# A change to a kernel

A Trainium2 kernel in Tile for eight cores. Each change is traced through the code before it is run; then its result is given, and at the end why.

## The inputs

From the reference program:

~~~python
kernel_name = 'mk_recurrent_d2_jaxref_r8_68408b'
~~~

The reference program's inputs, by name, type and shape, before any split over the cores:

~~~text
L0_attn_x: bfloat16 [1, 2048, 128]
L0_attn_kernel: bfloat16 [3, 16, 128, 64]
L0_attn_WO: bfloat16 [1, 1024, 128]
L0_ffn_W1: bfloat16 [512, 128]
L0_ffn_b1: bfloat16 [512]
L0_ffn_W2: bfloat16 [128, 512]
L0_ffn_b2: bfloat16 [128]
L1_attn_qkv_w: bfloat16 [3072, 128]
L1_attn_out_w: bfloat16 [128, 1024]
L1_attn_bias_p: bfloat16 [16, 1, 1]
L1_attn_bias_a: bfloat16 [16, 1, 1]
L1_attn_rope_freqs: bfloat16 [32]
L1_ffn_Wr: bfloat16 [128, 8]
L1_ffn_br: bfloat16 [8]
L1_ffn_ln_g: bfloat16 [128]
L1_ffn_ln_b: bfloat16 [128]
L1_ffn_W1: bfloat16 [8, 128, 512]
L1_ffn_b1: bfloat16 [8, 512]
L1_ffn_W2: bfloat16 [8, 512, 128]
L1_ffn_b2: bfloat16 [8, 128]
~~~

## The kernel

This version passes the check below.

~~~python
import math
import concourse.bass as bass
from concourse import mybir
F32 = mybir.dt.float32
BF = mybir.dt.bfloat16
HF = mybir.dt.float16
I32 = mybir.dt.int32
AF = mybir.ActivationFunctionType
OP = mybir.AluOpType
AX = mybir.AxisListType
EPS = 1e-5
TWO_PI = 2.0 * math.pi
C1 = 6.28125
C2 = TWO_PI - C1
MAGIC = 12582912.0
PI_LO = 3.1415925
NCH = 4
GROUPS = [list(range(8))]
def input_shard_spec():
    cores = ("core_a", "core_b", "hbm")
    return {
        "L0_attn_kernel": (None, cores, None, None),
        "L1_attn_bias_p": (cores, None, None),
        "L1_attn_bias_a": (cores, None, None),
    }
SLOT = 0.93
BIAS_SHIFT = 50.0
R_RANGE = ((1e-8, 1.0), (1e-30, 1e-8))
class Plan:
    def __init__(self):
        self.now = 0.0
        self.clock = {"V": 0.0, "A": 0.0, "G": 0.0}
        self.ready = 0.0
        self.main = True
        self.last = 0.0
    def op(self, eng, cost):
        start = self.now + (0.05 if self.main else 0.65)
        if eng == "A" and not self.main:
            start = self.now + SLOT
            self.now += cost
        self.clock[eng] = max(self.clock[eng], start) + cost
        if not self.main:
            self.after(self.clock[eng])
    def after(self, t):
        self.ready = max(self.ready, t)
class Paced:
    def __init__(self, eng, name, plan):
        self._e, self._n, self._p = eng, name, plan
    def __getattr__(self, attr):
        fn = getattr(self._e, attr)
        def call(*args, **kw):
            size = 1
            for ap in list(args[:1]) + [kw.get(k) for k in ("out", "in_", "in0")]:
                shape = getattr(ap, "shape", None)
                if shape is not None:
                    size = max(size, math.prod(shape[1:]))
            per = {"V": 0.001, "A": 0.00085, "G": 0.002 if attr == "tensor_tensor" else 0.0012}[self._n]
            base = {"V": 0.13, "A": 0.2, "G": 0.1 if attr == "tensor_tensor" else 0.3}[self._n]
            self._p.op(self._n, kw.pop("est", base + per * size))
            return fn(*args, **kw)
        return call
def kernel(tc, ins, outs):
    nc = tc.nc
    out = outs[0]
    x_in = ins["L0_attn_x"]
    plan = Plan()
    V, A, G, PE = Paced(nc.vector, "V", plan), Paced(nc.scalar, "A", plan), Paced(nc.gpsimd, "G", plan), nc.tensor
    ldram = nc.dram_tensor("log_rows", [2, 4096], F32)
    fdram = nc.dram_tensor("bias_rows", [2, 4096], BF)
    from contextlib import ExitStack
    outer = ExitStack()
    with outer:
        sb = outer.enter_context(tc.sbuf_pool(name="sb", bufs=1))
        es = outer.enter_context(ExitStack())
        wk = es.enter_context(tc.sbuf_pool(name="wk", bufs=2))
        ep = es.enter_context(tc.sbuf_pool(name="ep", bufs=4))
        ps_s = es.enter_context(tc.tile_pool(name="ps_s", bufs=2, space=bass.MemoryType.PSUM))
        ps_a = es.enter_context(tc.tile_pool(name="ps_a", bufs=1, space=bass.MemoryType.PSUM))
        ps_m = es.enter_context(tc.tile_pool(name="ps_m", bufs=1, space=bass.MemoryType.PSUM))
        es.enter_context(tc.manual_schedule())
        def T(shape, dt, name):
            return sb.tile(shape, dt, name=name)
        def misc(dt=F32, track="b"):
            if dt != F32:
                return ps_m.tile([128, 1024], dt, name="misc_h" + track, tag="misc" + track)
            return ps_m.tile([128, 512], F32, name="misc" + track, tag="misc" + track)
        xt = [T([128, 4, 128], BF, f"xt{c}") for c in range(NCH)]
        w0 = T([128, 3, 2, 64], BF, "w0")
        prow = T([1, 4], BF, "prow")
        frow = T([1, 32], BF, "frow")
        def load_x(c):
            nc.sync.dma_start(
                out=xt[c][:], in_=x_in[0, c * 512 : (c + 1) * 512, :].rearrange("(p a) d -> p a d", a=4)
            )
        load_x(0)
        nc.sync.dma_start(out=w0[:], in_=ins["L0_attn_kernel"][:].rearrange("c h m d -> m c h d"))
        load_x(1)
        nc.scalar.dma_start(out=prow[:, 0:2], in_=ins["L1_attn_bias_p"][:].rearrange("h a b -> (a b) h"))
        nc.scalar.dma_start(out=prow[:, 2:4], in_=ins["L1_attn_bias_a"][:].rearrange("h a b -> (a b) h"))
        load_x(2)
        load_x(3)
        nc.scalar.dma_start(out=frow[:], in_=ins["L1_attn_rope_freqs"][:].rearrange("(o f) -> o f", o=1))
        A.preload_act_table_set("natural_log_exp_and_others")
        w1n = T([128, 4, 128], BF, "w1n")
        nc.sync.dma_start(out=w1n[:], in_=ins["L0_ffn_W1"][:].rearrange("(ft p) e -> p ft e", p=128))
        w2n = T([128, 512], BF, "w2n")
        nc.sync.dma_start(out=w2n[:], in_=ins["L0_ffn_W2"][:, :])
        fb1 = T([1, 512], BF, "fb1")
        nc.sync.dma_start(out=fb1[:], in_=ins["L0_ffn_b1"][:].rearrange("(o f) -> o f", o=1))
        fb2 = T([1, 128], BF, "fb2")
        nc.sync.dma_start(out=fb2[:], in_=ins["L0_ffn_b2"][:].rearrange("(o f) -> o f", o=1))
        pid = nc.sync.partition_id()
        xo = T([128, 2, 128], BF, "xo")
        for c in range(NCH):
            nc.sync.dma_start(
                out=xo[64 * (c % 2) : 64 * (c % 2) + 64, c // 2, :], in_=x_in[0, bass.ds(pid * 64 + c * 512, 64), :]
            )
        qw = T([128, 3, 128], BF, "qw")
        for s in range(3):
            nc.sync.dma_start(out=qw[:, s, :], in_=ins["L1_attn_qkv_w"][bass.ds(pid * 128 + s * 1024, 128), :])
        wo0 = T([128, 8, 128], BF, "wo0")
        wo_v = ins["L0_attn_WO"][0].rearrange("(d r hl) m -> hl d r m", r=8, hl=2)
        for hl in range(2):
            nc.sync.dma_start(out=wo0[hl * 64 : (hl + 1) * 64, :, :], in_=wo_v[hl])
        ow = T([128, 1024], BF, "ow")
        nc.sync.dma_start(out=ow[:], in_=ins["L1_attn_out_w"][:, :])
        wr = T([128, 8], BF, "wr")
        nc.sync.dma_start(out=wr[:], in_=ins["L1_ffn_Wr"][:, :])
        br = T([1, 8], BF, "br")
        nc.sync.dma_start(out=br[:], in_=ins["L1_ffn_br"][:].rearrange("(o f) -> o f", o=1))
        gb = T([1, 256], BF, "gb")
        nc.sync.dma_start(out=gb[:, 0:128], in_=ins["L1_ffn_ln_g"][:].rearrange("(o f) -> o f", o=1))
        nc.sync.dma_start(out=gb[:, 128:256], in_=ins["L1_ffn_ln_b"][:].rearrange("(o f) -> o f", o=1))
        mw1 = T([128, 8, 512], BF, "mw1")
        nc.sync.dma_start(out=mw1[:], in_=ins["L1_ffn_W1"][:].rearrange("e d f -> d e f"))
        mb1 = T([8, 512], BF, "mb1")
        nc.sync.dma_start(out=mb1[:], in_=ins["L1_ffn_b1"][:, :])
        mw2 = T([128, 4, 8, 128], BF, "mw2")
        for ft in range(4):
            nc.sync.dma_start(
                out=mw2[:, ft], in_=ins["L1_ffn_W2"][:, ft * 128 : (ft + 1) * 128, :].rearrange("e p d -> p e d")
            )
        mb2 = T([8, 128], BF, "mb2")
        nc.sync.dma_start(out=mb2[:], in_=ins["L1_ffn_b2"][:, :])
        identb = T([128, 128], BF, "identb")
        identh = T([128, 128], HF, "identh")
        identf = T([128, 128], F32, "identf")
        half = T([128, 16], F32, "half")
        onesb = T([1, 256], BF, "onesb")
        onesh = T([1, 256], HF, "onesh")
        onesf = T([1, 128], F32, "onesf")
        allone = T([128, 128], BF, "allone")
        V.memset(allone[:], 1.0)
        V.memset(identb[:], 0.0)
        V.memset(onesb[:], 1.0)
        V.memset(half[:], -0.5)
        epst = T([128, 1], F32, "epst")
        V.memset(epst[:], EPS)
        shift = T([128, 1], F32, "shift")
        V.memset(shift[:], BIAS_SHIFT)
        V.memset(onesh[:], 1.0)
        V.memset(onesf[:], 1.0)
        G.affine_select(out=identb[:], in_=identb[:], pattern=[[-1, 128]], base=0, channel_multiplier=1,
                        compare_op=OP.not_equal, fill=1.0)
        dist_i = T([128, 32], I32, "dist_i")
        G.iota(dist_i[:], pattern=[[1, 32]], base=-2047, channel_multiplier=32)
        posa_i = T([128, 96], I32, "posa_i")
        G.iota(posa_i[:, 0:32], pattern=[[64, 32]], base=0, channel_multiplier=0)
        G.iota(posa_i[:, 32:96], pattern=[[1, 64]], base=0, channel_multiplier=0)
        iota8_i = T([128, 8], I32, "iota8_i")
        G.iota(iota8_i[:], pattern=[[1, 8]], base=0, channel_multiplier=0)
        warm = misc(F32, "a")
        for _ in range(4):
            PE.matmul(warm[:], lhsT=allone[:], rhs=allone[:].unsqueeze(1).to_broadcast([128, 4, 128]), start=True, stop=True)
        V.tensor_copy(out=identh[:], in_=identb[:])
        dist = T([128, 32], F32, "dist")
        dist_f = T([128, 32], F32, "dist_f")
        V.tensor_copy(out=dist_f[:], in_=dist_i[:])
        V.scalar_tensor_tensor(out=dist[:], in0=dist_f[:], scalar=-1.0, in1=dist_f[:], op0=OP.mult, op1=OP.max)
        pab = T([128, 8], F32, "pab")
        kb = T([128, 2, 32], F32, "kb")
        frw = T([128, 2, 32], BF, "frw")
        frow4 = T([1, 4, 32], BF, "frow4")
        ang = T([128, 96], F32, "ang")
        rk = T([128, 2, 96], F32, "rk")
        rr = T([128, 2, 96], F32, "rr")
        sc_t = T([128, 2, 96], F32, "sc_t")
        def params():
            V.tensor_copy(out=frow4[:], in_=frow[:].unsqueeze(1).to_broadcast([1, 4, 32]))
            pm = misc()
            PE.matmul(pm[:, 0:4], lhsT=onesb[:, 0:128], rhs=prow[:], start=True, stop=True)
            PE.matmul(pm[:, 4:5], lhsT=frow4[:].rearrange("o a f -> o (a f)"), rhs=onesb[:, 0:1], start=True, stop=True)
            V.tensor_copy(out=pab[:, 4:5], in_=pm[:, 4:5])
            V.tensor_scalar(out=pab[:, 0:4], in0=pm[:, 0:4], scalar1=0.01, scalar2=None, op0=OP.max)
            V.tensor_scalar(out=pab[:, 0:2], in0=pab[:, 0:2], scalar1=-1.0, scalar2=None, op0=OP.mult)
            for h in range(2):
                A.activation(kb[:, h, :], dist[:], AF.Ln, scale=pab[:, 2 + h : 3 + h], bias=1.0)
            for h in range(2):
                A.activation(frw[:, h, :], kb[:, h, :], AF.Exp, scale=pab[:, h : h + 1], bias=shift[:, 0:1])
            for h in range(2):
                nc.sync.dma_start(out=fdram[h].rearrange("(p j) -> p j", j=32), in_=frw[:, h, :])
            for h in range(2):
                nc.sync.dma_start(out=TB[:, h, :], in_=bass.AP(fdram, h * 4096, [[1, 128], [1, 3968]]))
        def angles():
            V.tensor_scalar(out=ang[:], in0=posa_i[:], scalar1=pab[:, 4:5], scalar2=None, op0=OP.mult)
            for k in range(2):
                V.tensor_scalar(out=rk[:, k], in0=ang[:], scalar1=1.0 / TWO_PI, scalar2=0.25 * k, op0=OP.mult, op1=OP.add)
            V.tensor_scalar(out=rk[:], in0=rk[:], scalar1=MAGIC, scalar2=None, op0=OP.add)
            V.tensor_scalar(out=rk[:], in0=rk[:], scalar1=MAGIC, scalar2=None, op0=OP.subtract)
            angb = ang[:].unsqueeze(1).to_broadcast([128, 2, 96])
            V.scalar_tensor_tensor(out=rr[:], in0=rk[:], scalar=-C1, in1=angb, op0=OP.mult, op1=OP.add)
            V.scalar_tensor_tensor(out=rr[:], in0=rk[:], scalar=-C2, in1=rr[:], op0=OP.mult, op1=OP.add)
            V.tensor_scalar(out=rr[:, 1], in0=rr[:, 1], scalar1=math.pi / 2, scalar2=None, op0=OP.add)
            V.tensor_scalar(out=rr[:], in0=rr[:], scalar1=PI_LO, scalar2=-PI_LO, op0=OP.min, op1=OP.max)
        TB = T([128, 2, 3968], BF, "TB")
        xnT = T([128, 2048], HF, "xnT")
        Q0 = T([128, 2048], HF, "Q0")
        K0 = T([128, 2048], HF, "K0")
        V0 = T([128, 16, 2, 65], HF, "V0")
        Q1 = T([128, 2048], BF, "Q1")
        K1 = T([128, 2048], BF, "K1")
        V1 = T([128, 16, 2, 65], BF, "V1")
        def rstd_of(var, n, tag):
            ve = wk.tile([128, n], F32, name="ve_" + tag)
            V.tensor_scalar(out=ve[:], in0=var, scalar1=EPS, scalar2=None, op0=OP.add)
            rs = wk.tile([128, n], F32, name="rs_" + tag)
            G.tensor_tensor(out=rs[:], in0=ve[:], in1=half[:, 0:n], op=OP.pow, est=0.3 + 0.17 * n)
            return rs
        mv0 = T([128, 16, 2], F32, "mv0")
        rs0 = T([128, 16], F32, "rs0")
        nm0 = T([128, 4], F32, "nm0")
        ln0 = T([128, 16], F32, "ln0")
        def l0_stats(c):
            sts = [wk.tile([128, 6], F32, name="st0", bufs=5) for _ in range(4)]
            for a in range(4):
                V.bn_stats(out=sts[a][:], in_=xt[c][:, a, :])
            for a in range(4):
                V.bn_aggr(out=mv0[:, 4 * c + a, :], in_=sts[a][:])
        def l0_rstd(c0, c1):
            cs = slice(4 * c0, 4 * c1)
            A.activation(ln0[:, cs], mv0[:, cs, 1], AF.Ln, bias=epst[:, 0:1])
            A.activation(rs0[:, cs], ln0[:, cs], AF.Exp, scale=-0.5)
        def l0_norm(c):
            xn = wk.tile([128, 4, 128], HF, name="xn0")
            for a in range(4):
                V.tensor_scalar(out=xn[:, a, :], in0=xt[c][:, a, :], scalar1=mv0[:, 4 * c + a, 0:1],
                                scalar2=rs0[:, 4 * c + a : 4 * c + a + 1], op0=OP.subtract, op1=OP.mult)
            return xn
        def l0_t(c, xn):
            cs = slice(c * 512, (c + 1) * 512)
            pt = misc(HF, "a")
            for a in range(4):
                PE.transpose(pt[:, a * 128 : (a + 1) * 128], xn[:, a, :], identh[:])
            ev = A.copy if c == 0 else V.tensor_copy
            ev(out=xnT[:, cs].rearrange("d (p a) -> d p a", a=4),
               in_=pt[:, 0:512].rearrange("d (a p) -> d p a", a=4))
        def l0_proj(c, which, track, ev):
            cs = slice(c * 512, (c + 1) * 512)
            p = misc(F32, track)
            PE.matmul(p[:], lhsT=w0[:, which], rhs=xnT[:, cs], start=True, stop=True)
            ev(out=(Q0, K0)[which][:, cs], in_=p[:])
        def l0_v(c, track):
            pv = misc(F32, track)
            for a in range(4):
                PE.matmul(pv[:, a * 128 : (a + 1) * 128], lhsT=xnT[:, c * 512 + a * 128 : c * 512 + (a + 1) * 128],
                          rhs=w0[:, 2], start=True, stop=True)
            V.tensor_copy(out=V0[:, 4 * c : 4 * c + 4, :, 0:64],
                          in_=pv[:].rearrange("t (a h d) -> t a h d", a=4, h=2))
        def ternary():
            srcs = (w1n[:].rearrange("p f e -> p (f e)"), w2n[:])
            ab = wk.tile([128, 2], F32, name="tern_ab")
            for i in range(2):
                V.tensor_reduce(out=ab[:, i : i + 1], in_=srcs[i], axis=AX.X, op=OP.add, apply_absolute_value=True)
            yield
            abh = wk.tile([128, 3, 2], BF, name="tern_abh")
            tmp = wk.tile([128, 2, 2], F32, name="tern_tmp")
            V.tensor_copy(out=abh[:, 0], in_=ab[:])
            V.tensor_sub(out=tmp[:, 0], in0=ab[:], in1=abh[:, 0])
            V.tensor_copy(out=abh[:, 1], in_=tmp[:, 0])
            V.tensor_sub(out=tmp[:, 1], in0=tmp[:, 0], in1=abh[:, 1])
            V.tensor_copy(out=abh[:, 2], in_=tmp[:, 1])
            yield
            pt = misc()
            for k in range(3):
                PE.matmul(pt[:, 0:2], lhsT=allone[:], rhs=abh[:, k], start=(k == 0), stop=(k == 2))
            th = wk.tile([128, 2, 2], F32, name="tern_th")
            V.tensor_scalar(out=th[:, 0], in0=pt[:, 0:2], scalar1=1.0 / 65536.0, scalar2=1e-8, op0=OP.mult, op1=OP.max)
            V.tensor_scalar(out=th[:, 1], in0=th[:, 0], scalar1=-0.5, scalar2=None, op0=OP.mult)
            V.tensor_scalar(out=th[:, 0], in0=th[:, 0], scalar1=0.5, scalar2=None, op0=OP.mult)
            for i, wT in enumerate((w1T, w2T)):
                neg = wk.tile([128, 512], BF, name="tern_neg")
                pos = wk.tile([128, 512], BF, name="tern_pos")
                V.tensor_scalar(out=neg[:], in0=srcs[i], scalar1=th[:, 1, i : i + 1], scalar2=None, op0=OP.is_lt, est=0.3)
                V.tensor_scalar(out=pos[:], in0=srcs[i], scalar1=th[:, 0, i : i + 1], scalar2=None, op0=OP.is_gt, est=0.3)
                V.tensor_sub(out=pos[:], in0=pos[:], in1=neg[:], est=0.35)
                yield
                pw = misc(BF)
                for k in range(4):
                    PE.transpose(pw[:, k * 128 : (k + 1) * 128], pos[:, k * 128 : (k + 1) * 128], identb[:])
                V.tensor_copy(out=wT[:], in_=pw[:, 0:512].rearrange("e (k f) -> e k f", k=4))
                yield
        g0 = T([128, 2, 128], F32, "g0")
        def silu_into(dst, z):
            th = wk.tile([128, 128], F32, name="silu_t")
            A.activation(th[:], z, AF.Tanh, scale=0.5)
            V.tensor_scalar(out=th[:], in0=th[:], scalar1=0.5, scalar2=0.5, op0=OP.mult, op1=OP.add)
            V.tensor_mul(out=dst, in0=th[:], in1=z)
        w1T = T([128, 4, 128], BF, "w1T")
        w2T = T([128, 4, 128], BF, "w2T")
        def ffn0():
            mv = wk.tile([128, 2, 2], F32, name="mvo")
            for b in range(2):
                st = wk.tile([128, 6], F32, name="sto")
                V.bn_stats(out=st[:], in_=xo[:, b, :])
                V.bn_aggr(out=mv[:, b, :], in_=st[:])
            rs = rstd_of(mv[:, :, 1], 2, "own")
            yield
            xno = wk.tile([128, 2, 128], HF, name="xno")
            for b in range(2):
                V.tensor_scalar(out=xno[:, b, :], in0=xo[:, b, :], scalar1=mv[:, b, 0:1], scalar2=rs[:, b : b + 1],
                                op0=OP.subtract, op1=OP.mult)
            yield
            pt = misc(HF)
            for b in range(2):
                PE.transpose(pt[:, b * 128 : (b + 1) * 128], xno[:, b, :], identh[:])
            xoT = T([128, 256], HF, "xoT")
            V.tensor_copy(out=xoT[:], in_=pt[:, 0:256])
            yield
            yield from ternary()
            hp = T([128, 4, 256], F32, "hp")
            for k in range(2):
                ph = misc()
                for j in range(2):
                    f = 2 * k + j
                    PE.matmul(ph[:, j * 256 : (j + 1) * 256], lhsT=w1T[:, f, :], rhs=xoT[:], start=True, stop=False)
                    PE.matmul(ph[:, j * 256 : (j + 1) * 256], lhsT=fb1[:, f * 128 : (f + 1) * 128], rhs=onesh[:],
                              start=False, stop=True)
                V.tensor_copy(out=hp[:, 2 * k : 2 * k + 2, :], in_=ph[:].rearrange("p (j t) -> p j t", j=2))
                yield
            yield
            hT = T([128, 4, 256], HF, "hT")
            yield from need("ang")
            A.activation(sc_t[:], rr[:], AF.Sin)
            flags.add("sin")
            A.activation(hT[:], hp[:], AF.Gelu)
            A.preload_act_table_set("exp_and_others")
            yield
            for b in range(2):
                py = misc()
                for f in range(4):
                    PE.matmul(py[:, 0:128], lhsT=hT[:, f, b * 128 : (b + 1) * 128], rhs=w2T[:, f, :], start=(f == 0), stop=False)
                PE.matmul(py[:, 0:128], lhsT=onesh[:, 0:128], rhs=fb2[:], start=False, stop=True)
                z = wk.tile([128, 128], F32, name="z0")
                V.tensor_copy(out=z[:], in_=py[:, 0:128])
                yield
                silu_into(g0[:, b, :], z[:])
                yield
        qwT = T([128, 3, 128], BF, "qwT")
        qwTs = T([128, 2, 128], BF, "qwTs")
        owT = T([128, 8, 128], BF, "owT")
        wrf = T([128, 8], F32, "wrf")
        brf = T([1, 8], F32, "brf")
        gcol = T([128, 2], F32, "gcol")
        iota8 = T([128, 8], F32, "iota8")
        sel = T([8, 8, 128], BF, "sel")
        Cc = T([128, 2048], F32, "Cc")
        Ss = T([128, 2048], F32, "Ss")
        def l1_weights():
            pt = misc(BF)
            for s in range(3):
                PE.transpose(pt[:, s * 128 : (s + 1) * 128], qw[:, s, :], identb[:])
            V.tensor_copy(out=qwT[:], in_=pt[:, 0:384].rearrange("m (s f) -> m s f", s=3))
            v4 = pt[:, 0:256].rearrange("m (s h two d) -> m (s h) two d", s=2, h=2, two=2)
            o4 = qwTs[:].rearrange("m s (h two d) -> m (s h) two d", h=2, two=2)
            V.tensor_copy(out=o4[:, :, 0, :], in_=v4[:, :, 1, :])
            V.tensor_copy(out=o4[:, :, 1, :], in_=v4[:, :, 0, :])
            yield
            for k in range(2):
                pt = misc(BF)
                for j in range(4):
                    PE.transpose(pt[:, j * 128 : (j + 1) * 128], ow[:, (4 * k + j) * 128 : (4 * k + j + 1) * 128], identb[:])
                V.tensor_copy(out=owT[:, 4 * k : 4 * k + 4, :], in_=pt[:, 0:512].rearrange("f (j m) -> f j m", j=4))
                yield
            V.tensor_copy(out=wrf[:], in_=wr[:])
            V.tensor_copy(out=brf[:], in_=br[:])
            pg = misc()
            for k in range(2):
                PE.matmul(pg[:, k : k + 1], lhsT=gb[:, k * 128 : (k + 1) * 128], rhs=onesb[:, 0:1], start=True, stop=True)
            V.tensor_copy(out=gcol[:], in_=pg[:, 0:2])
            yield
            V.tensor_copy(out=iota8[:], in_=iota8_i[:])
            V.tensor_copy(out=identf[:], in_=identb[:])
            V.tensor_copy(out=sel[:], in_=identb[0:8, 0:8].unsqueeze(2).to_broadcast([8, 8, 128]))
        ssin = T([128, 96], F32, "ssin")
        def rope_prep():
            for q in range(4):
                V.tensor_scalar(out=ssin[q * 32 : (q + 1) * 32], in0=sc_t[q * 32 : (q + 1) * 32, 0], scalar1=(-1.0, 1.0)[q % 2],
                                scalar2=None, op0=OP.mult)
        def rope_tables(c):
            ca = sc_t[:, 1, 8 * c : 8 * c + 8].unsqueeze(2).to_broadcast([128, 8, 64])
            sa = sc_t[:, 0, 8 * c : 8 * c + 8].unsqueeze(2).to_broadcast([128, 8, 64])
            ssa = ssin[:, 8 * c : 8 * c + 8].unsqueeze(2).to_broadcast([128, 8, 64])
            cb = sc_t[:, 1, 32:96].unsqueeze(1).to_broadcast([128, 8, 64])
            sb_ = sc_t[:, 0, 32:96].unsqueeze(1).to_broadcast([128, 8, 64])
            ssb = ssin[:, 32:96].unsqueeze(1).to_broadcast([128, 8, 64])
            cs = slice(c * 512, (c + 1) * 512)
            t1 = wk.tile([128, 8, 64], F32, name="rt1")
            cv = Cc[:, cs].rearrange("p (a b) -> p a b", a=8)
            sv = Ss[:, cs].rearrange("p (a b) -> p a b", a=8)
            G.tensor_tensor(out=cv, in0=ca, in1=cb, op=OP.mult)
            G.tensor_tensor(out=t1[:], in0=sa, in1=sb_, op=OP.mult)
            G.tensor_tensor(out=cv, in0=cv, in1=t1[:], op=OP.subtract)
            yield
            t2 = wk.tile([128, 8, 64], F32, name="rt2")
            G.tensor_tensor(out=sv, in0=ssa, in1=cb, op=OP.mult)
            G.tensor_tensor(out=t2[:], in0=ca, in1=ssb, op=OP.mult)
            G.tensor_tensor(out=sv, in0=sv, in1=t2[:], op=OP.add)
            yield
        accs = [None, None]
        Rall = T([128, 8, 2, 4], F32, "Rall")
        def score(u):
            L, qc, t = u
            Qm, Km = (Q0, K0) if L == 0 else (Q1, K1)
            s = ps_s.tile([128, 2, 512], F32, name="score")
            for h in range(2):
                hp = slice(h * 64, (h + 1) * 64)
                PE.matmul(s[:, h, :], lhsT=Km[hp, t * 128 : (t + 1) * 128], rhs=Qm[hp, qc * 512 : (qc + 1) * 512],
                          start=True, stop=True)
            return s
        def expo(u, s):
            L = u[0]
            e = ep.tile([128, 2, 512], HF if L == 0 else BF, name=f"e{L}", tag="e", bufs=5)
            A.activation(e[:], s[:], AF.Exp, scale=(1.0 / 65536.0 if L == 0 else 0.125), est=0.0)
            return e
        def on_pool(u):
            return u[0] == 1 and u[1] > 0 and u[2] in (1, 4, 7, 10)
        def biased(u, e):
            L, qc, t = u
            if L == 0:
                return e
            e2 = ep.tile([128, 2, 512], BF, name="em", bufs=6)
            x0 = qc * 512 - t * 128 + 1920
            W = G if on_pool(u) else V
            W.tensor_tensor(out=e2[:], in0=e[:], in1=TB[:, :, x0 : x0 + 512], op=OP.mult, est=2.1 if on_pool(u) else 0.61)
            return e2
        simple = [False]
        part = T([128, 2, 4, 65], F32, "part")
        def save_part():
            for h in range(2):
                V.tensor_copy(out=part[:, h], in_=accs[h][:])
        def av(u, e):
            L, qc, t = u
            Vm = V0 if L == 0 else V1
            split = L == 1 and qc == 0 and not simple[0]
            first, last = t == 0 or (split and t == 12), t == 15 or (split and t == 11)
            if first:
                accs[0] = ps_a.tile([128, 4, 65], F32, name="acc0")
                accs[1] = ps_a.tile([128, 4, 65], F32, name="acc1")
            for h in range(2):
                for qt in range(4):
                    PE.matmul(accs[h][:, qt, :], lhsT=e[:, h, qt * 128 : (qt + 1) * 128], rhs=Vm[:, t, h, :],
                              start=(first and qt == 0), stop=(last and qt == 3))
        sent_at = {}
        def finish(L, qc):
            dt, ident = (HF, identh) if L == 0 else (BF, identb)
            on = wk.tile([128, 4, 128], dt, name=f"on{L}")
            num = accs
            if L == 1 and qc == 0 and not simple[0]:
                num = [part[:, h] for h in range(2)]
                for h in range(2):
                    V.tensor_tensor(out=part[:, h], in0=accs[h][:], in1=part[:, h], op=OP.add)
            for h in range(2):
                V.reciprocal(out=Rall[:, 4 * L + qc, h, :], in_=num[h][:, :, 64])
            for h in range(2):
                R = Rall[:, 4 * L + qc, h, :]
                V.tensor_tensor(out=on[:, :, h * 64 : (h + 1) * 64], in0=num[h][:, :, 0:64],
                                in1=R.unsqueeze(2).to_broadcast([128, 4, 64]), op=OP.mult)
            yield
            pt = misc(dt, "a")
            for qt in range(4):
                PE.transpose(pt[:, qt * 128 : (qt + 1) * 128], on[:, qt, :], ident[:])
            os_ = wk.tile([128, 8, 64], dt, name=f"osend{L}")
            V.tensor_copy(out=os_[:], in_=pt[:, 0:512].rearrange("f (r i) -> f r i", r=8))
            a2a(orecv[L][qc], os_)
            sent_at[L, qc] = plan.ready
        orecv = [[T([128, 8, 64], HF if L == 0 else BF, f"or{L}{c}") for c in range(NCH)] for L in range(2)]
        xg = [T([128, 8, 64], BF, f"xg{c}") for c in range(NCH)]
        fin = [T([64, 8, 128], BF, f"fin{c}") for c in range(NCH)]
        okr = T([128, 8, 2], BF, "okr")
        data = [t[:] for t in orecv[0] + orecv[1] + xg + fin]
        cc = es.enter_context(tc.collective(replica_groups=GROUPS, shared_outs=data + [okr[:]], sems=17))
        sem_i = [0]
        def send(dst, src, **kw):
            s = cc.sems[sem_i[0]]
            sem_i[0] += 1
            inc = cc.remote_dma_broadcast_einops(dst[:], src, remote_sem=s, **kw)
            cc.wait_inc(s, inc, acquire=[dst[:]])
            plan.after(max(plan.clock["G"], plan.clock["V"]) + 1.7)
        def a2a(dst, src):
            send(dst, src[:], rearrange="R p S f -> S p R f")
        def ag(dst, src):
            send(dst, src, repeat="R p f -> S p R f")
        x1 = T([128, 2, 128], F32, "x1")
        xn1 = T([128, 2, 128], F32, "xn1")
        mv1 = T([128, 2, 2], F32, "mv1")
        rs1 = T([128, 2], F32, "rs1")
        xn1T = T([128, 2, 128], F32, "xn1T")
        g1 = T([128, 2, 128], F32, "g1")
        def bank(L, c):
            return "b" if L == 0 and c in (1, 2) else "a"
        def out_proj(L, c):
            o = 64 * (c % 2)
            w = wo0 if L == 0 else owT
            pp = misc(F32, bank(L, c))
            for r in range(8):
                PE.matmul(pp[o : o + 64, 0:128], lhsT=orecv[L][c][:, r, :], rhs=w[:, r, :], start=(r == 0), stop=(r == 7))
            return pp[o : o + 64, 0:128]
        def combine0(c):
            b, rows = c // 2, slice(64 * (c % 2), 64 * (c % 2) + 64)
            pp = out_proj(0, c)
            t = wk.tile([128, 128], F32, name="cmb")
            V.tensor_mul(out=t[rows], in0=pp, in1=g0[rows, b, :])
            V.tensor_add(out=x1[rows, b, :], in0=t[rows], in1=xo[rows, b, :])
            st = wk.tile([128, 6], F32, name="st1")
            V.bn_stats(out=st[rows], in_=x1[rows, b, :])
            V.bn_aggr(out=mv1[rows, b, :], in_=st[rows])
            ve = wk.tile([128, 1], F32, name="ve1")
            V.tensor_scalar(out=ve[rows], in0=mv1[rows, b, 1:2], scalar1=EPS, scalar2=None, op0=OP.add)
            G.tensor_tensor(out=rs1[rows, b : b + 1], in0=ve[rows], in1=half[rows, 0:1], op=OP.pow, est=0.5)
            yield
            V.tensor_scalar(out=xn1[rows, b, :], in0=x1[rows, b, :], scalar1=mv1[rows, b, 0:1],
                            scalar2=rs1[rows, b : b + 1], op0=OP.subtract, op1=OP.mult)
            yield
            pt = misc(F32, bank(0, c))
            PE.transpose(pt[:, 0:64], xn1[rows, b, :], identf[rows, rows])
            xs = wk.tile([128, 64], BF, name="xs")
            V.tensor_copy(out=xs[:], in_=pt[:, 0:64])
            ag(xg[c], xs[:])
            V.tensor_copy(out=xn1T[:, b, rows], in_=pt[:, 0:64])
        def l1_proj(c):
            cs = slice(c * 512, (c + 1) * 512)
            xr = xg[c][:].rearrange("d r i -> d (r i)")
            xv = wk.tile([128, 4, 128], BF, name="xv")
            G.tensor_copy(out=xv[:], in_=xr.rearrange("d (a p) -> d a p", p=128)[:, :, ::-1])
            def qk(s, dst):
                p1 = misc(F32, bank(0, c))
                PE.matmul(p1[:], lhsT=qwT[:, s, :], rhs=xr, start=True, stop=True)
                m1 = wk.tile([128, 512], BF, name="m1")
                V.tensor_tensor(out=m1[:], in0=p1[:], in1=Cc[:, cs], op=OP.mult)
                yield
                p2 = misc(F32, bank(0, c))
                PE.matmul(p2[:], lhsT=qwTs[:, s, :], rhs=xr, start=True, stop=True)
                m2 = wk.tile([128, 512], BF, name="m2")
                V.tensor_tensor(out=m2[:], in0=p2[:], in1=Ss[:, cs], op=OP.mult)
                dv = dst[:, cs].rearrange("f (a p) -> f a p", p=128)
                W = G if c in (1, 2) or s == 0 else V
                W.tensor_tensor(out=(dv[:, :, ::-1] if s == 1 else dv), in0=m1[:].rearrange("f (a p) -> f a p", p=128),
                                in1=m2[:].rearrange("f (a p) -> f a p", p=128), op=OP.add)
                yield
            yield from qk(1, K1)
            pv = misc(F32, bank(0, c))
            for a in range(4):
                PE.matmul(pv[:, a * 128 : (a + 1) * 128], lhsT=xv[:, a, :], rhs=qwT[:, 2, :], start=True, stop=True)
            V.tensor_copy(out=V1[:, 4 * c : 4 * c + 4, :, 0:64],
                          in_=pv[:].rearrange("t (a h d) -> t a h d", a=4, h=2))
            yield
            flags.add(("kv", 1, c))
            yield from qk(0, Q1)
            flags.add(("q", 1, c))
        def moe(b):
            pl = misc()
            PE.matmul(pl[:, 0:8], lhsT=xn1T[:, b, :], rhs=wrf[:], start=True, stop=False)
            PE.matmul(pl[:, 0:8], lhsT=onesf[:], rhs=brf[:], start=False, stop=True)
            lg = wk.tile([128, 8], F32, name="lg")
            V.tensor_copy(out=lg[:], in_=pl[:, 0:8])
            mx = wk.tile([128, 4], F32, name="mx")
            V.reduce_max(out=mx[:, 0:1], in_=lg[:], axis=AX.X)
            V.tensor_scalar(out=mx[:, 1:2], in0=mx[:, 0:1], scalar1=-1.0, scalar2=None, op0=OP.mult)
            yield
            ex = wk.tile([128, 8], F32, name="ex")
            A.activation(ex[:], lg[:], AF.Exp, bias=mx[:, 1:2])
            yield
            V.reduce_sum(out=mx[:, 2:3], in_=ex[:], axis=AX.X)
            gate = wk.tile([128, 1], F32, name="gate")
            V.reciprocal(out=gate[:], in_=mx[:, 2:3])
            yield
            eq = wk.tile([128, 8], F32, name="eq")
            V.tensor_scalar(out=eq[:], in0=lg[:], scalar1=mx[:, 0:1], scalar2=None, op0=OP.is_equal)
            V.scalar_tensor_tensor(out=eq[:], in0=eq[:], scalar=-8.0, in1=iota8[:], op0=OP.mult, op1=OP.add)
            V.tensor_reduce(out=mx[:, 3:4], in_=eq[:], axis=AX.X, op=OP.min)
            oh = wk.tile([128, 8], F32, name="oh")
            V.tensor_scalar(out=oh[:], in0=eq[:], scalar1=mx[:, 3:4], scalar2=None, op0=OP.is_equal)
            yield
            ohb = wk.tile([128, 8], BF, name="ohb")
            V.tensor_copy(out=ohb[:], in_=oh[:])
            yield
            po = misc(BF)
            PE.transpose(po[0:8, 0:128], ohb[:], identb[:])
            ohT = wk.tile([8, 128], BF, name="ohT")
            V.tensor_copy(out=ohT[:], in_=po[0:8, 0:128])
            v2 = wk.tile([128, 2], F32, name="v2")
            V.tensor_mul(out=v2[:, 0:1], in0=rs1[:, b : b + 1], in1=rs1[:, b : b + 1])
            V.tensor_mul(out=v2[:, 0:1], in0=v2[:, 0:1], in1=mv1[:, b, 1:2])
            V.tensor_scalar(out=v2[:, 0:1], in0=v2[:, 0:1], scalar1=EPS, scalar2=None, op0=OP.add)
            G.tensor_tensor(out=v2[:, 1:2], in0=v2[:, 0:1], in1=half[:, 0:1], op=OP.pow, est=0.5)
            yield
            xb = wk.tile([128, 128], BF, name="xb")
            V.tensor_scalar(out=xb[:], in0=xn1[:, b, :], scalar1=v2[:, 1:2], scalar2=None, op0=OP.mult)
            yield
            pt = misc(BF)
            PE.transpose(pt[:, 0:128], xb[:], identb[:])
            xl = wk.tile([128, 128], BF, name="xl")
            V.tensor_scalar(out=xl[:], in0=pt[:, 0:128], scalar1=gcol[:, 0:1], scalar2=gcol[:, 1:2], op0=OP.mult, op1=OP.add)
            yield
            xm = wk.tile([128, 8, 128], BF, name="xm")
            for k in range(2):
                pb = misc()
                for j in range(4):
                    PE.matmul(pb[:, j * 128 : (j + 1) * 128], lhsT=sel[:, 4 * k + j, :], rhs=ohT[:], start=True, stop=True)
                V.tensor_tensor(out=xm[:, 4 * k : 4 * k + 4, :], in0=pb[:].rearrange("p (j t) -> p j t", j=4),
                                in1=xl[:].unsqueeze(1).to_broadcast([128, 4, 128]), op=OP.mult)
                yield
            yield
            ph = misc()
            for f in range(4):
                fs = slice(f * 128, (f + 1) * 128)
                for e in range(8):
                    PE.matmul(ph[:, fs], lhsT=mw1[:, e, fs], rhs=xm[:, e, :], start=(e == 0), stop=False)
                PE.matmul(ph[:, fs], lhsT=mb1[:, fs], rhs=ohT[:], start=False, stop=True)
                yield
            hr = wk.tile([128, 4, 128], BF, name="hr")
            V.tensor_scalar(out=hr[:], in0=ph[:].rearrange("p (f t) -> p f t", f=4), scalar1=0.0, scalar2=None, op0=OP.max)
            yield
            ya = wk.tile([128, 128], F32, name="ya")
            for k in range(2):
                py = misc()
                for f in range(4):
                    PE.matmul(py[:], lhsT=hr[:, f, :], rhs=mw2[:, f, 4 * k : 4 * k + 4, :], start=(f == 0), stop=(f == 3))
                for j in range(4):
                    e = 4 * k + j
                    if e == 0:
                        V.tensor_scalar(out=ya[:], in0=py[:, 0:128], scalar1=oh[:, 0:1], scalar2=None, op0=OP.mult)
                    else:
                        V.scalar_tensor_tensor(out=ya[:], in0=py[:, j * 128 : (j + 1) * 128], scalar=oh[:, e : e + 1],
                                               in1=ya[:], op0=OP.mult, op1=OP.add)
                    if j % 2:
                        yield
            yield
            pb2 = misc()
            PE.matmul(pb2[:, 0:128], lhsT=ohT[:], rhs=mb2[:], start=True, stop=True)
            V.tensor_add(out=ya[:], in0=ya[:], in1=pb2[:, 0:128])
            yield
            V.tensor_scalar(out=ya[:], in0=ya[:], scalar1=gate[:], scalar2=None, op0=OP.mult)
            yield
            silu_into(g1[:, b, :], ya[:])
        def combine1(c):
            b, rows = c // 2, slice(64 * (c % 2), 64 * (c % 2) + 64)
            pp = out_proj(1, c)
            t = wk.tile([128, 128], F32, name="cmb")
            V.tensor_mul(out=t[rows], in0=pp, in1=g1[rows, b, :])
            xf = wk.tile([64, 128], BF, name="xf")
            V.tensor_add(out=t[rows], in0=t[rows], in1=x1[rows, b, :])
            V.tensor_copy(out=xf[:], in_=t[rows])
            ag(fin[c], xf[:])
            yield
            nc.sync.dma_start(out=out[0, c * 512 : (c + 1) * 512, :].rearrange("(r i) d -> i r d", r=8), in_=fin[c][:])
        G.memset(V0[:, :, :, 64:65], 1.0)
        l0_stats(0)
        l0_rstd(0, 1)
        xn_c = l0_norm(0)
        l0_t(0, xn_c)
        l0_stats(1)
        l0_rstd(1, 2)
        l0_proj(0, 0, "a", V.tensor_copy)
        l0_proj(0, 1, "b", A.copy)
        xn_1 = l0_norm(1)
        def prologue_rest():
            xn = xn_1
            for c in range(1, NCH):
                l0_t(c, xn)
                yield
                l0_proj(c, 1, "a", A.copy if c == 1 else V.tensor_copy)
                l0_v(c, "b")
                flags.add(("kv", 0, c))
                if c == 1:
                    l0_stats(2)
                    l0_rstd(2, 3)
                    xn = l0_norm(2)
                if c == 2:
                    l0_stats(3)
                    l0_rstd(3, 4)
                    xn = l0_norm(3)
                yield
            l0_proj(1, 0, "a", V.tensor_copy)
            flags.add(("q", 0, 1))
            yield
            params()
            yield
            angles()
            flags.add("ang")
            yield
            for c in range(2, NCH):
                l0_proj(c, 0, "a", V.tensor_copy)
                flags.add(("q", 0, c))
                yield
        def pool_work():
            G.memset(V1[:, :, :, 64:65], 1.0)
            yield from need("sin")
            rope_prep()
            for qc in range(NCH):
                yield from rope_tables(qc)
                flags.add(("rope", qc))
        flags = set()
        def need(*names):
            while not flags.issuperset(names):
                yield
        def mark(name, gen):
            yield from gen
            flags.add(name)
        def waits(n):
            for _ in range(n):
                yield
        def chain0(c):
            yield from need(("sent", 0, c))
            plan.after(sent_at[0, c])
            yield
            yield from need("ffn0", "w1")
            yield from combine0(c)
            flags.add(("x1", c))
            yield
            yield from need("w1", ("rope", c))
            yield from l1_proj(c)
        def chain1(c):
            yield from need(("sent", 1, c))
            plan.after(sent_at[1, c])
            yield
            yield from need(("moe", c // 2))
            yield from combine1(c)
        def moe_after(b):
            yield from need(("x1", 2 * b), ("x1", 2 * b + 1))
            yield from moe(b)
            flags.add(("moe", b))
        flags.update({("kv", 0, 0), ("q", 0, 0)})
        units = [(0, qc, t) for qc in range(NCH) for t in range(16)]
        units += [(1, 0, t) for t in range(12)] + [(1, 1, t) for t in range(16)] + [(1, 0, t) for t in range(12, 16)]
        units += [(1, qc, t) for qc in range(2, NCH) for t in range(16)]
        tracks = {"f": [], "d": [], "a": [], "b": [], "c": []}
        def pump(force=False):
            plan.main = False
            moved = False
            for name, q in tracks.items():
                while q:
                    if force and moved and name in "bc":
                        break
                    if not force and (q[0][1] > plan.now + 0.75 or (name != "f" and plan.clock["V"] > plan.now + (1.7 if n < 64 else 1.3))):
                        break
                    plan.ready = 0.0
                    try:
                        next(q[0][0])
                        q[0][1] = plan.ready
                        moved = moved or plan.ready > 0.0
                        if force and name != "c":
                            plan.last = plan.ready
                        break
                    except StopIteration:
                        r = plan.ready
                        q.pop(0)
                        if q:
                            q[0][1] = max(q[0][1], r)
            plan.main = True
        def spawn(track, gen, ready=0.0):
            tracks[track].append([gen, ready])
        l0_v(0, "a")
        spawn("a", prologue_rest())
        pend = []
        hold = 0
        sc_next = score(units[0])
        prev = None
        n = 0
        while n < len(units) or pend or prev:
            if n < len(units):
                s_cur = sc_next
                if n + 1 < len(units):
                    L, qc, t = units[n + 1]
                    k = 0
                    while not flags.issuperset({("kv", L, t // 4), ("q", L, qc)}):
                        pump(True)
                        plan.now = max(plan.now, plan.last - 0.65)
                        k += 1
                        assert k < 200
                    if k:
                        print("late unit", units[n + 1], k)
                    sc_next = score(units[n + 1])
                e = expo(units[n], s_cur)
                cur = (n, units[n], e)
            else:
                cur = None
            if prev:
                pend.append((prev[0], prev[1], biased(prev[1], prev[2])))
            prev = cur
            done = 0
            while pend and done < 2 and not hold:
                for j, (k, u, e2) in enumerate(pend):
                    lag = 4 if on_pool(u) else 2 if u[0] == 1 else 1
                    if (k + lag <= n or n >= len(units)) and (j == 0 or (u[2] not in (0, 15) and u[1] == pend[0][1][1])) \
                            and (u[2] != 15 or j == 0):
                        break
                else:
                    break
                if j and pend[0][1][2] == 0:
                    break
                pend.pop(j)
                av(u, e2)
                done += 1
                if u == (1, 0, 11):
                    save_part()
                    hold = 2
                    break
                if u[2] == 15:
                    f = finish(u[0], u[1])
                    plan.main = False
                    next(f)
                    plan.main = True
                    spawn("f", mark(("sent", u[0], u[1]), f), plan.clock["V"])
                    spawn("d" if u[:2] == (0, 2) else bank(u[0], u[1]), (chain0 if u[0] == 0 else chain1)(u[1]))
                    hold = 2
                    break
            if hold:
                hold -= 1
            if n == 12:
                spawn("c", pool_work())
            if n == 3:
                spawn("b", mark("ffn0", ffn0()))
                spawn("b", mark("w1", l1_weights()))
            if n == 40:
                spawn("b", moe_after(0))
            if n == 80:
                spawn("b", moe_after(1))
            pump()
            n += 1
            plan.now += SLOT
        def safe_flags():
            ok = wk.tile([128, 2, 32], F32, name="ok")
            r = Rall[:].rearrange("p (l c) h q -> p l (c h q)", l=2)
            for l in range(2):
                V.tensor_scalar(out=ok[:, l], in0=r[:, l], scalar1=R_RANGE[l][0], scalar2=None, op0=OP.is_ge)
                V.scalar_tensor_tensor(out=ok[:, l], in0=r[:, l], scalar=R_RANGE[l][1], in1=ok[:, l], op0=OP.is_le, op1=OP.mult)
            okp = wk.tile([128, 4], F32, name="okp")
            V.tensor_reduce(out=okp[:, 0:1], in_=ok[:].rearrange("p l c -> p (l c)"), axis=AX.X, op=OP.min)
            oks = wk.tile([128, 2], BF, name="oks")
            V.tensor_copy(out=oks[:], in_=okp[:, 0:1].to_broadcast([128, 2]))
            ag(okr, oks[:])
        spawned = False
        while any(tracks.values()):
            pump(True)
            if not spawned and ("sent", 1, 3) in flags:
                safe_flags()
                spawned = True
        pf = misc(F32, "b")
        PE.matmul(pf[0:1, 0:16], lhsT=allone[:, 0:1], rhs=okr[:].rearrange("p r k -> p (r k)"), start=True, stop=True)
        cnt = T([1, 4], F32, "cnt")
        V.tensor_reduce(out=cnt[:, 0:1], in_=pf[0:1, 0:16], axis=AX.X, op=OP.add)
        flag = T([1, 1], I32, "flag")
        V.tensor_scalar(out=flag[:], in0=cnt[:, 0:1], scalar1=2047.5, scalar2=None, op0=OP.is_lt)
        es.close()
        unsafe = nc.values_load(flag[0:1, 0:1], min_val=0, max_val=1)
        with tc.If(unsafe > 0):
            es = outer.enter_context(ExitStack())
            with es:
                wk = es.enter_context(tc.sbuf_pool(name="wk2", bufs=1))
                ps_s = es.enter_context(tc.tile_pool(name="ps_s2", bufs=2, space=bass.MemoryType.PSUM))
                ps_a = es.enter_context(tc.tile_pool(name="ps_a2", bufs=1, space=bass.MemoryType.PSUM))
                ps_m = es.enter_context(tc.tile_pool(name="ps_m2", bufs=1, space=bass.MemoryType.PSUM))
                cc = es.enter_context(tc.collective(replica_groups=GROUPS, shared_outs=data, sems=16))
                sem_i[0] = 0
                simple[0] = True
                kbl = wk.tile([128, 2, 32], F32, name="kbl", bufs=1)
                LT = wk.tile([128, 2, 3968], F32, name="LT", bufs=1)
                for h in range(2):
                    V.tensor_scalar(out=kbl[:, h], in0=kb[:, h], scalar1=pab[:, h : h + 1], scalar2=None, op0=OP.mult)
                    nc.sync.dma_start(out=ldram[h].rearrange("(p j) -> p j", j=32), in_=kbl[:, h, :])
                for h in range(2):
                    nc.sync.dma_start(out=LT[:, h, :], in_=bass.AP(ldram, h * 4096, [[1, 128], [1, 3968]]))
                def safe_attention(L, qc):
                    Qm, Km = (Q0, K0) if L == 0 else (Q1, K1)
                    scale = 1.0 / 65536.0 if L == 0 else 0.125
                    mrow = wk.tile([1, 2, 512], F32, name="mrow", bufs=1)
                    for h in range(2):
                        hp = slice(h * 64, (h + 1) * 64)
                        pr = misc(F32, "b")
                        for j in range(4):
                            q0 = qc * 512 + j * 128
                            mx = wk.tile([128, 8], F32, name="smx")
                            for k in range(4):
                                p = misc(F32, "a")
                                PE.matmul(p[:], lhsT=Qm[hp, q0 : q0 + 128], rhs=Km[hp, k * 512 : (k + 1) * 512],
                                          start=True, stop=True)
                                if L == 0:
                                    V.reduce_max(out=mx[:, k : k + 1], in_=p[:], axis=AX.X)
                                else:
                                    b_ = wk.tile([128, 4, 128], F32, name="sb")
                                    for t in range(4):
                                        x0 = q0 - (4 * k + t) * 128 + 1920
                                        V.scalar_tensor_tensor(out=b_[:, t], in0=p[:, t * 128 : (t + 1) * 128], scalar=scale,
                                                               in1=LT[:, h, x0 : x0 + 128], op0=OP.mult, op1=OP.add)
                                    V.reduce_max(out=mx[:, k : k + 1], in_=b_[:].rearrange("p t c -> p (t c)"), axis=AX.X)
                            V.reduce_max(out=mx[:, 4:5], in_=mx[:, 0:4], axis=AX.X)
                            PE.matmul(pr[0:1, j * 128 : (j + 1) * 128], lhsT=mx[:, 4:5], rhs=identf[:], start=True, stop=True)
                        V.tensor_scalar(out=mrow[:, h], in0=pr[0:1, :], scalar1=(-1.0 if L == 0 else -8.0), scalar2=None,
                                        op0=OP.mult)
                    for t in range(16):
                        u = (L, qc, t)
                        s = ps_s.tile([128, 2, 512], F32, name="score2")
                        x0 = qc * 512 - t * 128 + 1920
                        for h in range(2):
                            hp = slice(h * 64, (h + 1) * 64)
                            PE.matmul(s[:, h, :], lhsT=Km[hp, t * 128 : (t + 1) * 128], rhs=Qm[hp, qc * 512 : (qc + 1) * 512],
                                      start=True, stop=False)
                            PE.matmul(s[:, h, :], lhsT=onesf[:], rhs=mrow[:, h], start=False, stop=True)
                        e = wk.tile([128, 2, 512], HF if L == 0 else BF, name=f"se{L}")
                        if L == 0:
                            A.activation(e[:], s[:], AF.Exp, scale=scale)
                        else:
                            z = wk.tile([128, 2, 512], F32, name="sz")
                            V.scalar_tensor_tensor(out=z[:], in0=s[:], scalar=scale, in1=LT[:, :, x0 : x0 + 512],
                                                   op0=OP.mult, op1=OP.add)
                            A.activation(e[:], z[:], AF.Exp)
                        av(u, e)
                def run(gen):
                    for _ in gen or ():
                        pass
                for qc in range(NCH):
                    safe_attention(0, qc)
                    run(finish(0, qc))
                    run(combine0(qc))
                    run(l1_proj(qc))
                run(moe(0))
                run(moe(1))
                for qc in range(NCH):
                    safe_attention(1, qc)
                    run(finish(1, qc))
                    run(combine1(qc))
~~~

## The check

Each version is built for the chip and then run in the instruction-level simulator with its race detector on. The run must end, and the outputs must be finite and agree with the reference within bounds. A version can fail by a data race, a semaphore race, a deadlock, NaN or inf, wrong values, a read of memory that it has not written, or a refusal by the build. The simulator fills memory that was never written with NaN and refuses most reads of bytes that still belong to an earlier tile. Tile gives a tile its slot at its first write; tiles of one tag take their slots in the order in which the code first writes them, while other ready work may be reordered; a deadlock over slots is found when the kernel is built.

## Change 1, to the kernel above

~~~diff
--- before.py
+++ after.py
@@ -55,7 +55,7 @@
                 if shape is not None:
                     size = max(size, math.prod(shape[1:]))
             per = {"V": 0.001, "A": 0.00085, "G": 0.002 if attr == "tensor_tensor" else 0.0012}[self._n]
-            base = {"V": 0.13, "A": 0.2, "G": 0.1 if attr == "tensor_tensor" else 0.3}[self._n]
+            base = {"V": 0.08, "A": 0.2, "G": 0.1 if attr == "tensor_tensor" else 0.3}[self._n]
             self._p.op(self._n, kw.pop("est", base + per * size))
             return fn(*args, **kw)
         return call
@@ -507,7 +507,7 @@
         xn1T = T([128, 2, 128], F32, "xn1T")
         g1 = T([128, 2, 128], F32, "g1")
         def bank(L, c):
-            return "b" if L == 0 and c in (1, 2) else "a"
+            return "b" if L == 0 and c == 1 else "a"
         def out_proj(L, c):
             o = 64 * (c % 2)
             w = wo0 if L == 0 else owT
@@ -752,7 +752,7 @@
                 while q:
                     if force and moved and name in "bc":
                         break
-                    if not force and (q[0][1] > plan.now + 0.75 or (name != "f" and plan.clock["V"] > plan.now + (1.7 if n < 64 else 1.3))):
+                    if not force and (q[0][1] > plan.now + 0.9 or (name != "f" and plan.clock["V"] > plan.now + 2.0)):
                         break
                     plan.ready = 0.0
                     try:
@@ -761,6 +761,8 @@
                         moved = moved or plan.ready > 0.0
                         if force and name != "c":
                             plan.last = plan.ready
+                        if name == "b" and 0.0 < plan.ready <= plan.now + 0.9:
+                            continue
                         break
                     except StopIteration:
                         r = plan.ready
~~~

### Trace

1. Hunks in order.
 - `Paced`: the base cost for "V" goes from 0.13 to 0.08. Only the Python-side plan changes; no operand does.
 - `bank`: (0,2) now returns "a". Chain 2's `misc` tiles in `out_proj`, `combine0` and `l1_proj` move from PSUM tag `miscb` to `misca`, each with one slot of one bank.
 - `pump` gate: the lookahead goes from 0.75 to 0.9, and the V limit from 1.7/1.3 to 2.0.
 - `pump` continue: track "b" may take several steps in one call.

2. Does the new bank also move chain 2 to another track? The spawn reads `"d" if u[:2] == (0, 2) else bank(...)`, so chain 2 stays on "d". Track "d" now shares `misca` with "a" and "f".

3. With one slot, a fault needs a `misca` tile that is read or written after a yield while another generator takes the tag.
 - `combine0`: `pp` is read by `V.tensor_mul` before the first yield. `pt` is transposed into and copied to `xs` and `xn1T` in one step.
 - `qk`: `p1` and `p2` are each consumed by a `V.tensor_tensor` before the yield. `pv` is copied to `V1` before the yield.
 - `finish`: `pt` goes to `os_` in one step.
 - `l0_t`, `l0_proj` and `combine1` evacuate in the step that fills.
 No `misca` tile crosses a yield, so any interleaving of f, d and a is safe.

4. Tag `miscb` does have tiles that cross yields: in `moe`, `ph` is filled over four yields and `py` is read across `if j % 2: yield`. Who else can take `miscb` then? `ffn0`, `l1_weights`, chain 1 and both `moe` calls are queued serially on "b". `l0_v` and `params` run in `prologue_rest`, ahead of chain 0 on "a", and `moe(0)` needs ("x1",0). Chain 2 was the one outsider, and its new bank takes it away. `pf` comes after the tracks drain. With "b" running faster this separation matters, and it holds.

5. Does `continue` loop for ever or skip a guard? A `need` yield performs no operation, so `plan.ready` stays 0.0 and `0.0 < plan.ready` fails. A working step advances V or another clock until the gate or `plan.now + 0.9` stops it. Under force, `moved` is true on re-entry and `name in "bc"` breaks. Flags are still tested in the generators.

6. Can the forced loop starve and hit `assert k < 200`? Queue b is ffn0, w1, chain0(1) (spawned near n=33), moe 0 (n=40), moe 1 (n=80). Queue a is the prologue, chain0(0), chain0(3), then the chain1s. `ffn0` needs "ang" from a; chain 0 needs w1 from b; moe 1 needs chains 2 and 3, on d and a. No queue waits on an item behind itself, and the remaining steps are tens rather than 200.

7. In `l1_proj`, SBUF tags in `wk` with two slots can cross yields: `xv` (several yields) and `m1` (one). Could chains 0, 1 and 2 be in `l1_proj` together, so that a third `xv` waits on a reader issued later? (0,2) finishes near n=50, and chain 2 then needs two transfers of about 1.7 and `combine0`, so `l1_proj(2)` starts around n=55. Chains 0 and 1 wait on w1 and on rope 0 and 1. The four rope tables cost about 6.7 each on G, some seven slots apiece, so chains 0 and 1 run in roughly n=35 to 50. The looser gate and lower V cost tend to pull them earlier. Chain 3 queues behind chain 0 on "a" and starts near n=67. Two live `xv` is the likely maximum. This is an estimate, not an exact count.

8. Other tiles: `cmb`, `ve1`, `xs` and `silu_t` live within one step. `e` (5 slots) and `em` (6) follow `pend`, `lag` and `hold`, which count n and never read the plan, so their lifetimes are unchanged.

9. Data order: `score` waits for ("kv",L,t//4) and ("q",L,qc); `rope_prep` for "sin"; `combine1` for the moe flag. The V1 memset precedes every rope flag, hence every L1 key. Sends still total 8+4+4+1 = 17 semaphores, assigned identically on all cores.

10. Column placement: chain 2's `out_proj` has o = 0, writing partitions 0–63 of its bank; only the bank changed. Tile orders engines on a bank through its dependencies.

11. No certain fault was found. The riskiest new access is chain 2's `misca` tiles among those of tracks a and f; it closes because `V.tensor_mul(out=t[rows], in0=pp, ...)` and its like read each tile before the yield. The residue is a slot deadlock on `xv` or `m1` if three chains overlap, which the timing makes unlikely. The forecast is a pass.

Verdict before the run: it passes the check (chance of passing: 85 in 100).

### Result

The version passed the check.

## Why change 1 passed

A near version deadlocked:

~~~text
concourse.bass_interp.DeadlockException: Deadlock detected!
Tile miscb_1789 (needed by I-1790, InstMatmult from kernel.py::547) is waiting for a slot of tag 'miscb' (without tag= or offset=, a tile's tag is its name) of pool 'ps_m' (bufs=1); all of that tag's slots are held by miscb_1764.
If the tiles on a line above must be live at the same time, raise bufs= for their tag or give some of them another tag.
Core 0, ins I-1792, InstTensorTensor from kernel.py::60 deadlocked waiting for instruction I-1790, InstMatmult from kernel.py::547 to complete in instruction I-1792
[cut]
~~~

From that version to this one:

~~~diff
--- before.py
+++ after.py
@@ -508,5 +508,5 @@
         g1 = T([128, 2, 128], F32, "g1")
         def bank(L, c):
-            return "b" if L == 0 and c in (1, 2) else "a"
+            return "b" if L == 0 and c == 1 else "a"
         def out_proj(L, c):
             o = 64 * (c % 2)
~~~

`moe` holds tiles of tag `miscb` across yields. `ph` is filled in four steps, and `py` is still read after `if j % 2: yield`. `ps_m` has `bufs=1`, so any other generator that takes `miscb` between those steps needs a slot that `moe`'s own later instructions must free.

Chain 2 runs on its own track, because the spawn says `"d" if u[:2] == (0, 2)`. The line that keeps it out is `return "b" if L == 0 and c == 1 else "a"`: its tiles use `misca`, where every tile that a track takes is written and evacuated within one step. Chain 1 keeps `miscb`, but shares queue "b" with `moe`, so the two run in turn.

In the near version `c in (1, 2)` put chain 2 back on `miscb`. Counted from the hunk header, the blamed `kernel.py::547` is the `p1` matmul in `qk`; I-1792, the multiply after it, waits. The message does not name `miscb_1764`; by elimination it is `ph` or `py` of a `moe` call, the only `miscb` tiles live across a yield, and by timing probably of `moe(0)`. The matmul was issued ahead of work needed to free that slot.

The starting kernel also has `c in (1, 2)`; only the pacing of `pump`, which kept the steps apart, protected it there. The deciding rules, one slot per tag until its holder is released and, under `tc.manual_schedule()`, each engine issuing its instructions in the order written, come from the code and the message.

On a chip. No chip run of this version is shown, and a pass in the simulator leaves that open.

The trace in hindsight. The forecast was right. Step 4 decided it: it named `ph` and `py` crossing yields and chain 2 as "the one outsider", and saw the new bank remove it. Step 3 completed it by finding no `misca` tile that crosses a yield. The recounts agree: 17 sends, and six Pool multiplies or adds of 1.124 per rope table, about 6.7. Step 7, on three chains sharing `xv` or `m1`, and the bound of 200 in step 6 rested on estimates; the pass settles both for this build. Step 11 ranked the `misca` sharing as riskiest, while the near run shows that the `miscb` separation of step 4 carried the result.

To carry over. When generators on separate tracks share a one-slot PSUM tag, list each tile that stays live across a yield, and check that no generator on another track can take that tag meanwhile; pacing alone does not guarantee it.
